# A change to a kernel

A Trainium2 kernel in raw Bass. Each change is traced through the code before it is run; then its result is given, and at the end why.

## The inputs

From the reference program:

~~~python
kernel_name = 'mk_sandwich_d1_jaxref_r4_cadaa4'
_drawn_inputs = setup_inputs
def setup_inputs(seed: int=0):
    np.random.seed(seed)
    _w = jnp.asarray
    def _L0_attn_setup():
        import math
        import jax, jax.numpy as jnp
        import numpy as np
        D_MODEL = 512
        NUM_HEADS = 16
        D_HEAD = D_MODEL // NUM_HEADS
        THETA = 10000.0
        def _rope_tables(seq_len, d_head):
            idx = jnp.arange(0, d_head, 2, dtype=jnp.float32)
            inv_freq = THETA ** (-idx / d_head)
            angles = jnp.arange(seq_len, dtype=jnp.float32)[:, None] * inv_freq[None, :]
            return (jnp.cos(angles), jnp.sin(angles))
        def _apply_rope(x, cos, sin):
            B, H, S, d = x.shape
            xp = x.reshape(B, H, S, d // 2, 2)
            xe, xo = (xp[..., 0], xp[..., 1])
            rot = jnp.stack([xe * cos - xo * sin, xe * sin + xo * cos], axis=-1)
            return rot.reshape(B, H, S, d)
        key = jax.random.key(seed)
        k_x, k_q, k_k, k_v, k_o = jax.random.split(key, 5)
        std = math.sqrt(2.0 / (D_MODEL + D_MODEL))
        x = jax.random.normal(k_x, (4, 512, D_MODEL), dtype=jnp.float32)
        Wq = jax.random.normal(k_q, (D_MODEL, D_MODEL), dtype=jnp.float32) * std
        Wk = jax.random.normal(k_k, (D_MODEL, D_MODEL), dtype=jnp.float32) * std
        Wv = jax.random.normal(k_v, (D_MODEL, D_MODEL), dtype=jnp.float32) * std
        Wo = jax.random.normal(k_o, (D_MODEL, D_MODEL), dtype=jnp.float32) * std
        return {'x': x, 'Wq': Wq, 'Wk': Wk, 'Wv': Wv, 'Wo': Wo}
    _L0_attn_in = _L0_attn_setup()
    def _L0_ffn_setup():
        import jax, jax.numpy as jnp
        import numpy as np
        E = 64
        K = 8
        D = 512
        F = 128
        FS = 128
        key = jax.random.key(seed)
        ks = jax.random.split(key, 9)
        s = 0.02
        return {'x': jax.random.normal(ks[0], (2, 256, D), jnp.float32), 'router_w': jax.random.normal(ks[1], (E, D), jnp.float32) * s, 'Wg': jax.random.normal(ks[2], (E, F, D), jnp.float32) * s, 'Wu': jax.random.normal(ks[3], (E, F, D), jnp.float32) * s, 'Wd': jax.random.normal(ks[4], (E, D, F), jnp.float32) * s, 'Wsg': jax.random.normal(ks[5], (FS, D), jnp.float32) * s, 'Wsu': jax.random.normal(ks[6], (FS, D), jnp.float32) * s, 'Wsd': jax.random.normal(ks[7], (D, FS), jnp.float32) * s, 'Wse': jax.random.normal(ks[8], (1, D), jnp.float32) * s}
    _L0_ffn_in = _L0_ffn_setup()
    _d = {'L0_attn_x': _L0_attn_in['x'], 'L0_attn_Wq': _L0_attn_in['Wq'], 'L0_attn_Wk': _L0_attn_in['Wk'], 'L0_attn_Wv': _L0_attn_in['Wv'], 'L0_attn_Wo': _L0_attn_in['Wo'], 'L0_ffn_router_w': _L0_ffn_in['router_w'], 'L0_ffn_Wg': _L0_ffn_in['Wg'], 'L0_ffn_Wu': _L0_ffn_in['Wu'], 'L0_ffn_Wd': _L0_ffn_in['Wd'], 'L0_ffn_Wsg': _L0_ffn_in['Wsg'], 'L0_ffn_Wsu': _L0_ffn_in['Wsu'], 'L0_ffn_Wsd': _L0_ffn_in['Wsd'], 'L0_ffn_Wse': _L0_ffn_in['Wse']}
    _x0 = _d['L0_attn_x']
    _d['L0_attn_x'] = jax.random.normal(jax.random.fold_in(jax.random.key(seed), 1), (4, 512, 512), dtype=_x0.dtype)
    del _x0
    return _d
def setup_inputs(seed=0):
    import zlib
    import numpy as np
    out = dict(_drawn_inputs(seed))
    spreads = {}
    factors = {}
    for name, (base, spread) in spreads.items():
        noise = np.random.default_rng([zlib.crc32(name.encode()), seed]).standard_normal(out[name].shape)
        drawn = base * np.exp(spread * noise) if base else spread * noise
        out[name] = jnp.asarray(drawn.astype(out[name].dtype))
    for name, factor in factors.items():
        out[name] = (out[name] * factor).astype(out[name].dtype)
    return out
~~~

## The kernel

This version passes the check below. Parts that the changes do not touch are left out, as marked.

~~~python
from contextlib import ExitStack
import numpy as np
import concourse.bass as bass
from concourse import mybir
FP32 = mybir.dt.float32
FP16 = mybir.dt.float16
INT32 = mybir.dt.int32
ACT = mybir.ActivationFunctionType
ALU = mybir.AluOpType
AX = mybir.AxisListType
P = 128
B, S, D = 4, 512, 512
H, DH = 16, 32
E, K, F = 64, 8, 128
THETA = 10000.0
EPS = 1e-5
TB = S // P
TILES = B * TB
DC = D // P
HG = P // DH
G = H // HG
QKV = 3 * P
GATEUP = 2 * F
MASKED = -1.0e38
SCALE = float(DH) ** -0.5
WCOLS = DC * GATEUP + D
NW = 8
XROW = D + E
HIGH = (B * S * K + E * (P - 1)) // P + 1
RING = 16
STEPPED = tuple(m for m in range(B * S // P * K) if m % 2 == 1)
DEEP = 6
TABLES = 3
COLS = HIGH + 2 * DEEP
LATE = 3
EARLY = TILES - LATE
HEAD = DEEP + 2
FILL_A = {3: 0, 4: 1, 5: 3, 6: 4, 7: 6, 8: 8, 9: 9, 10: 11, 11: 12, 12: 14}
HIDE_AFTER = {n: i - 1 for i, n in FILL_A.items()}
FILL_B = {4: 2, 6: 5, 7: 7, 9: 10, 11: 13, 12: 15}
BLOCKS = G * TB
ATT = B * BLOCKS
LEAD_PROJ = 4
LEAD_QKT = 2
ON_ACT = 3
FIRST_STEPS = [("xt", 0), ("xt", 1), ("proj", 0), ("xt", 2), ("proj", 1), ("xt", 3), ("proj", 2), ("qkt", 0),
               ("proj", 3), ("qkt", 1)]
NOWHERE = TABLES * B * S
SUM_ON_PE = tuple(i for i in range(TILES) if i not in (0, 3, 5, 8, 10, 13, 15))
ADD_AT = {i: (i - 3,) for i in range(3, TILES - 1)}
ADD_AT.update({TILES - 1: (TILES - 4, TILES - 3), TILES: (TILES - 2,), TILES + 1: (TILES - 1,)})
NORM_X_AT = (BLOCKS - 6, BLOCKS - 5, BLOCKS - 3, BLOCKS - 2)
def sandwich_kernel(nc, x, wqkv, wo, router, experts, rope, mask, ident, before, ones, upto, below,
                    steps, count, token, out):
    ctx = ExitStack()
    with ctx:
        def sb(name, shape, dtype=FP32):
            return ctx.enter_context(nc.sbuf_tensor(name, shape, dtype))
        def sem(name):
            return ctx.enter_context(nc.semaphore(name))
        x_sb = sb("x_sb", [P, TILES, D])
        attn_t = sb("attn_t", [P, TILES, G, P])
        x2_t = sb("x2_t", [P, DC, B * S])
        wo_sb = sb("wo_sb", [P, G, D])
        router_sb = sb("router_sb", [P, DC, E + 1])
        rope_sb = sb("rope_sb", [P, TB, 2 * DH])
        mask_sb = sb("mask_sb", [P, S])
        ident_sb = sb("ident_sb", [P, P])
        before_sb = sb("before_sb", [P, P])
        ones_sb = sb("ones_sb", [P, P])
        upto_sb = sb("upto_sb", [E, E])
        below_sb = sb("below_sb", [E, E])
        steps_sb = sb("steps_sb", [E, TB * B])
        count_sb = sb("count_sb", [P, HIGH + 1])
        count_h = sb("count_h", [P, HIGH], FP16)
        token_sb = sb("token_sb", [P, TILES])
        logits = sb("logits", [P, TILES, E + 1])
        stats = sb("stats", [P, TILES, 6])
        moments = sb("moments", [P, TILES, 2])
        rstd = sb("rstd", [P, TILES])
        small = sb("small", [P, 4, 8])
        top = sb("top", [P, TILES, K])
        rt = sb("rt", [P, 5, TILES])
        slot_i = sb("slot_i", [P, TILES, K], INT32)
        part_i = sb("part_i", [P, 2, TILES, K], INT32)
        low_1 = sb("low_1", [P, RING, P], FP16)
        n_col = sb("n_col", [E, 4])
        n_cmp = sb("n_cmp", [E, TILES])
        ends_i = sb("ends_i", [1, E], INT32)
        pairs_i = sb("pairs_i", [1, 2], INT32)
        weights_i = sb("weights_i", [1, COLS], INT32)
        ring_i = sb("ring_i", [1, COLS // DEEP, DEEP + 2], INT32)
        col_i = sb("col_i", [1, COLS], INT32)
        token_i = sb("token_i", [P, COLS], INT32)
        idx = sb("idx", [P, DEEP, 2], INT32)
        first_i = sb("first_i", [P, HEAD], INT32)
        big = sb("big", [P, NW * WCOLS])
        wqkv_sb = big[:, 0:DC * G * QKV].rearrange("p (c g n) -> p c g n", c=DC, g=G)
        x_t = big[:, 6144:8192].rearrange("p (c n) -> p c n", c=DC)
        qk_t = big[:, 8192:10240].rearrange("p (a o n) -> p a o n", a=2, o=2)
        w_ring = big[:, :].rearrange("p (r n) -> p r n", r=NW)
        work = sb("work", [P, 5120])
        probs = work[:, 0:2048].rearrange("p (a n) -> p a n", a=4)
        rden = work[:, 2048:2176].rearrange("p (h d) -> p h d", h=HG)
        rden_t = work[:, 2176:2304]
        roped = work[:, 3072:3584].rearrange("p (a n) -> p a n", a=2)
        rope_cos = work[:, 3584:3840]
        rope_sin = work[:, 3840:4096]
        xn = work[:, 4096:5120].rearrange("p (a n) -> p a n", a=2)
        delta = work[:, 2048:3072].rearrange("p (a n) -> p a n", a=2)
        rows_t = work[:, 1152:2176].rearrange("p (a c n) -> p a c n", a=2, c=DC)
        gate = work[:, 3200:3456].rearrange("p (a n) -> p a n", a=2)
        hidden = work[:, 3456:3712].rearrange("p (a n) -> p a n", a=2)
        hidden_t = work[:, 3712:3968].rearrange("p (a n) -> p a n", a=2)
        late_gate = work[:, 2432:2432 + LATE * F].rearrange("p (a n) -> p a n", a=LATE)
        late_hidden = work[:, 2816:2816 + LATE * F].rearrange("p (a n) -> p a n", a=LATE)
        late_turned = work[:, 768:768 + LATE * F].rearrange("p (a n) -> p a n", a=LATE)
        qkv_all = sb("qkv_all", [P, 2 * TB * QKV])
        qkv = qkv_all[:, :].rearrange("p (a t n) -> p a t n", a=2, t=TB)
        chosen = qkv_all[:, 0:1024].rearrange("p (t e) -> p t e", e=E)
        earlier = qkv_all[:, 1024:2048 + E].rearrange("p (t e) -> p t e", e=E)
        table_f = qkv_all[:, 0:HIGH]
        table_z = qkv_all[:, HIGH:2 * HIGH]
        high_1 = qkv_all[:, 1024:1024 + RING * (HIGH + 1) // 2].bitcast(FP16).rearrange("p (a n) -> p a n", a=RING)
        stepped_f = qkv_all[:, 384:384 + HIGH + 1]
        step_d = qkv_all[:, 640:640 + HIGH]
        step_at = work[:, 640:640 + TILES * K].rearrange("p (t k) -> p t k", k=K)
        slot_f = work[:, 0:P].rearrange("p (t k) -> p t k", k=K)
        part_f = work[:, P:3 * P].rearrange("p (a t k) -> p a t k", a=2, k=K)
        n_rep = qkv_all[0:E, 2496:2496 + P]
        past_end = qkv_all[0:E, 2624:2624 + HIGH]
        prob_e = wo_sb[:, 0:2, :].rearrange("p a n -> p (a n)").rearrange("p (t e) -> p t e", e=E)
        slots = wo_sb[:, 2:4, :].rearrange("p a n -> p (a n)").rearrange("p (t e) -> p t e", e=E)
        unchosen = work[:, 384:512].rearrange("p (a e) -> p a e", a=2)
        top_e = work[:, 512:512 + TILES * K].rearrange("p (t k) -> p t k", k=K)
        probs_t = x2_t[:, 0:2, :].rearrange("p c n -> p (c n)").rearrange("p (a h k n) -> p a h k n", a=2, h=HG, k=TB)
        zeros = x2_t[:, 2:4, :]
        x2_flat = x2_t[:, :, :].rearrange("p c n -> p (c n)")
        rows = [x2_t[:, q // 2, q % 2 * XROW:(q % 2 + 1) * XROW] for q in range(DEEP)]
        y_sb = [x2_t[:, DC - 1, q * D:(q + 1) * D] for q in range(DC - 1)] + \
            [x2_t[:, c, (DC - 1) * D:DC * D] for c in range(DEEP - DC + 1)]
        y_shared = attn_t[:, :, :, :].rearrange("p t g n -> p t (g n)")
# ... lines 143 to 147 left out
        def table_of(q):
            return (q + 1) % TABLES
        def sums_of(i):
            return sums[i // TB][:, i % TB, :, :]
        neg_max = sb("neg_max", [P, 4])
        den = sb("den", [P, 4])
        x2_rows = nc.dram_tensor("x2_rows", (B * S, XROW), FP32).ap()
        all_sums = nc.dram_tensor("sum_rows", (TABLES * B * S, D), FP32).ap()
        sum_rows = [all_sums[p * B * S:(p + 1) * B * S, :] for p in range(TABLES)]
        all_sums_v = all_sums.rearrange("(s t p) d -> p t s d", s=TABLES, p=P)
        ps = ctx.enter_context(nc.psum_tensor("ps", [P, 8, 512], FP32))
# ... lines 159 to 166 left out
        NIN = 14
# ... lines 168 to 172 left out
        s_eps = sem("s_eps")
        s_ln = sem("s_ln")
        s_std = sem("s_std")
        s_rstd = sem("s_rstd")
# ... lines 177 to 244 left out
        s_xg_ps = sem("s_xg_ps")
        s_xg = sem("s_xg")
# ... lines 247 to 269 left out
        def y_bank(i):
            return ps[:, 7 if i == 0 else (6, 0, 1)[i % 3], :]
        def shared_y_bank(i):
            return ps[:, {TILES - 2: 6, TILES - 1: 7}.get(i, 5), :]
        def sum_bank(i):
            return ps[:, 4 + SUM_ON_PE.index(i) % 4, :]
        block = ctx.enter_context(nc.Block())
        x_v = x.rearrange("(t p) d -> p t d", p=P)
# ... lines 278 to 280 left out
        LOADS = [(ident_sb[:, :], ident), (rope_sb[:, :, :], rope),
# ... lines 282 to 286 left out
        def every_batch(body):
            for b in range(B):
                body(b, b == B - 1)
        @block.sync
        def _(sp):
            sp.dma_start(x_sb[:, 0, :], x_v[:, 0, :]).then_inc(s_x0[0], 16)
            sp.dma_start(ident_sb[:, :], ident).then_inc(s_in[I_IDENT], 16)
            sp.dma_start(x_sb[:, 1, :], x_v[:, 1, :]).then_inc(s_x0[1], 16)
            sp.dma_start(wqkv_sb[:, :, 0, :], wqkv[:, :, 0, :]).then_inc(s_in[I_WQKV0], 16)
            for t in range(2, TB):
                sp.dma_start(x_sb[:, t, :], x_v[:, t, :]).then_inc(s_x0[t], 16)
            sp.dma_start(*LOADS[I_ROPE]).then_inc(s_in[I_ROPE], 16)
            for b in range(1, B):
                sp.dma_start(x_sb[:, b * TB:(b + 1) * TB, :], x_v[:, b * TB:(b + 1) * TB, :]).then_inc(s_xin[b], 16)
            sp.dma_start(*LOADS[I_MASK]).then_inc(s_in[I_MASK], 16)
            sp.dma_start(wqkv_sb[:, :, 1, :], wqkv[:, :, 1, :]).then_inc(s_wqkv1, 16)
            sp.dma_start(wqkv_sb[:, :, 2:G, :], wqkv[:, :, 2:G, :]).then_inc(s_in[I_WQKV], 16)
            for i in range(I_WO, len(LOADS)):
                sp.dma_start(*LOADS[i]).then_inc(s_in[i], 16)
            sp.wait_ge(s_attn, ATT)
            for r in range(NW - 1):
                sp.dma_start(w_ring[:, r, :], experts[r]).then_inc(s_wl[r], 16)
            sp.dma_start(w_ring[:, NW - 1, :], experts[E]).then_inc(s_ws, 16)
            for i in range(TILES):
                sp.wait_ge(s_x2, i + 1)
                sp.dma_start(x2_v[:, i, 0:D], xn[:, i % 2, :]).then_inc(s_x2d[i % 2], 16)
            sp.wait_ge(s_comb, TILES)
            with nc.allow_non_contiguous_dma(reason="64 weights beside each row"):
                sp.dma_start(x2_v[:, :, D:XROW], prob_e).then_inc(s_combd, 16)
            for r in range(NW - 1):
                sp.wait_ge(s_wl[r], 16)
                sp.sem_inc(s_ready, 1)
            def keep_shared(lo, hi):
                sp.wait_ge(s_sy, hi)
                sp.dma_start(sums_v[0][:, lo:hi, :], y_shared[:, lo:hi, :]).then_inc(s_ysh, 16)
            sp.wait_ge(s_scatter[0], 32)
            keep_shared(0, 6)
            keep_shared(6, EARLY)
            sp.wait_ge(s_sdn, TILES)
            sp.dma_start(w_ring[:, NW - 1, :], experts[NW - 1]).then_inc(s_wl[NW - 1], 16)
            keep_shared(EARLY, TILES)
            sp.wait_ge(s_wl[NW - 1], 16)
            sp.sem_inc(s_ready, 1)
            sp.wait_ge(s_tables, 4)
            with sp.Fori(0, E // NW - 1) as j:
                for r in range(NW):
                    end = sp.value_load(ends_i[0:1, bass.ts(j * NW + r, 1)], min_val=1, max_val=HIGH)
                    sp.wait_ge(s_dn, end)
                    sp.dma_start(w_ring[:, r, :], experts[j * NW + (r + NW)]).then_inc(s_wl[r], 16)
                    if r >= 2:
                        sp.wait_ge(s_wl[r - 2], (j + 2) * 16)
                        sp.sem_inc(s_ready, 1)
                for r in range(NW - 2, NW):
                    sp.wait_ge(s_wl[r], (j + 2) * 16)
                    sp.sem_inc(s_ready, 1)
            sp.wait_ge(s_routed, 1)
            for i in range(TILES):
                sp.dma_start(sums_of(i), all_sums_v[:, i, :, :]).then_inc(s_sums[i], 16)
            for i in range(TILES):
                sp.wait_ge(s_fin, i + 1)
                sp.dma_start(out_v[:, i, :], x_sb[:, i, :]).then_inc(s_out, 16)
            sp.wait_ge(s_out, 16 * TILES)
        @block.gpsimd
        def _(pool):
# ... lines 351 to 370 left out
                pool.wait_ge(s_rope, n + 1)
            pool.memset(zeros, 0.0).then_inc(s_zero, 1)
            pool.wait_ge(s_in[I_ROPE], 16)
            rope_tile(0, 0, 0)
            rope_tile(1, 0, 1)
            rope_tile(2, 0, 2)
            rope_tile(3, 0, 3)
            pool.wait_ge(s_zero, 1)
            pool.wait_ge(s_in[I_WQKV], 16)
            for p in range(TABLES):
                for half in range(2):
                    pool.dma_start(sums_v[p][:, 8 * half:8 * half + 8, :],
                                   zeros.rearrange("p c n -> p (c n)").rearrange("p (t n) -> p t n", n=D)).then_inc(s_scatter[p], 16)
            def batch(b, last):
                for i in range(BLOCKS - (LEAD_PROJ if last else 0)):
                    rope_tile(b * BLOCKS + (i + LEAD_PROJ), (i // TB + 1) % G, i % TB)
            every_batch(batch)
            for i in range(TILES + 4):
                if i < TILES:
                    pool.wait_ge(s_stat, i + 1)
                    pool.tensor_tensor(out=x_sb[:, i, :], in0=x_sb[:, i, :], in1=delta[:, i % 2, :],
                                       op=ALU.add).then_inc(s_x1, 1)
                if i == 0:
                    pool.memset(earlier[:, 0, :], 0.0).then_inc(s_first, 1)
                if i >= 4:
                    k = i - 4
                    pool.wait_ge(s_chosen, k + 1)
                    if k == 0:
                        pool.wait_ge(s_first, 1)
                    else:
                        pool.wait_ge(s_prefix, k)
                    pool.tensor_tensor(out=earlier[:, k + 1, :], in0=earlier[:, k, :], in1=chosen[:, k, :],
                                       op=ALU.add).then_inc(s_prefix, 1)
            def gather(q, at):
                pool.indirect_dma_start(rows[q], None, x2_rows,
                                        bass.IndirectOffsetOnAxis(ap=at, axis=0)).then_inc(s_gather[q], 16)
            def scatter(q):
                p = table_of(q)
                pool.indirect_dma_start(all_sums, bass.IndirectOffsetOnAxis(ap=idx[:, q, 1:2], axis=0), y_sb[q],
                                        None, bounds_check=last_sum, oob_is_err=False,
                                        compute_op=ALU.add).then_inc(s_scatter[p], 16)
            last_sum = pool.to_reg(TABLES * B * S - 1)
            for p in range(2):
                pool.wait_ge(s_x2d[p], 16 * (TILES // 2))
            pool.wait_ge(s_combd, 16)
            pool.wait_ge(s_tables, 4)
            full = pool.value_load(pairs_i[0:1, 0:1], min_val=(B * S * K // P + DEEP - 2) // DEEP - 1,
                                   max_val=(HIGH + DEEP - 2) // DEEP - 1)
            pool.wait_ge(s_sgu, EARLY)
            pool.wait_ge(s_head, 1)
            for t in range(DEEP + 1):
                if t >= DEEP:
                    pool.wait_ge(s_xg_ps, t - DEEP + 1)
                    pool.wait_ge(s_weight, t - DEEP + 1)
                gather(t % DEEP, first_i[:, t:t + 1])
            def pass_tile(j, c, gathers):
                t = j * DEEP + (c + 1)
                if gathers:
                    pool.wait_ge(s_idx, t)
                    pool.wait_ge(s_xg_ps, t + 1)
                    pool.wait_ge(s_weight, t + 1)
                    pool.sem_inc(s_issue, 1)
                    gather((c + 1) % DEEP, idx[:, (c + 1) % DEEP, 0:1])
                pool.wait_ge(s_y, t)
                pool.wait_ge(s_scatter[table_of(c)], (j * 2 + (c // TABLES + 2)) * 16)
                pool.sem_inc(s_issue, 1)
                scatter(c)
            with pool.Fori(0, full) as j:
                for c in range(DEEP):
                    pass_tile(j, c, True)
            for c in range(DEEP):
                pass_tile(full, c, c < 2)
            pool.wait_ge(s_y, full * DEEP + (DEEP + 1))
            pool.wait_ge(s_scatter[table_of(0)], (full * 2 + 4) * 16)
            pool.sem_inc(s_issue, 1)
            scatter(0)
            for q in range(DEEP):
                pool.wait_ge(s_gather[q], (full + (2 if q < 3 else 1)) * 16)
                pool.sem_inc(s_issue, 1)
            pool.wait_ge(s_xg_ps, full * DEEP + (DEEP + 3))
            pool.sem_inc(s_issue, 1)
            pool.wait_ge(s_weight, full * DEEP + (DEEP + 2))
            pool.sem_inc(s_issue, 1)
            for p in range(TABLES):
                pool.wait_ge(s_scatter[p], (full * 2 + (5 if p == table_of(0) else 4)) * 16)
                pool.sem_inc(s_issue, 1)
            pool.sem_inc(s_routed, 1)
        @block.scalar
        def _(act):
            eps = small[:, 0, 3:4]
            act.wait_ge(s_eps, 1)
            for t in range(TB):
                act.wait_ge(s_ln, t + 1)
                act.activation(rstd[:, t:t + 1], moments[:, t, 1:2], ACT.Sqrt, bias=eps).then_inc(s_std, 1)
            def evac_xt(b4, t, bank):
                act.wait_ge(s_xt_ps, b4 + t + 1)
                act.activation(x_t[:, :, bass.ts(t, P)], bank.rearrange("p (c n) -> p c n", c=DC),
                               ACT.Copy).then_inc(s_xt, 1)
            def evac_qkv(n, g, t, bank):
                act.wait_ge(s_qkv_ps, n + 1)
                act.activation(qkv[:, g % 2, t, :], bank[:, 0:QKV], ACT.Copy).then_inc(s_qkv, 1)
            for kind, t in FIRST_STEPS:
                if kind == "xt":
                    evac_xt(0, t, first_xt_bank[t])
                if kind == "proj":
                    evac_qkv(t, 0, t, first_qkv_bank[t])
            for b in range(1, B):
                act.wait_ge(s_ln, TB + b)
                act.activation(rstd[:, b * TB:(b + 1) * TB], moments[:, b * TB:(b + 1) * TB, 1], ACT.Sqrt, bias=eps).then_inc(s_std, 1)
            def exp(k, qt, h):
                n = (qt + 1) * P
                act.wait_ge(s_masked, k * HG + (h + 1))
                if k > 0:
                    act.wait_ge(s_turned, k * HG - (HG - 1 - h))
                    if h == 0:
                        act.wait_ge(s_rden, k)
                act.activation(probs[:, h, 0:n], s_bank[h][:, 0:n], ACT.Exp, bias=neg_max[:, h:h + 1],
                               scale=-1.0, accum_out=den[:, h:h + 1]).then_inc(s_exp, 1)
            def evac_pt(k, i, h):
                qt = i % TB
                act.wait_ge(s_turned, k * HG + (h + 1))
                act.activation(probs_t[:, i % 2, h, 0:qt + 1, :],
                               pt_bank[h % 2].rearrange("p (k n) -> p k n", k=TB)[:, 0:qt + 1, :],
                               ACT.Copy).then_inc(s_pt, 1)
            def evac_rden(k):
                act.wait_ge(s_rden_ps, k + 1)
                if k > 0:
                    act.wait_ge(s_attn, k)
                act.activation(rden_t, rden_bank, ACT.Copy).then_inc(s_rden_t, 1)
            for h in range(HG):
                exp(0, 0, h)
            def batch(b, last):
                for i in range(BLOCKS):
                    k = b * BLOCKS + i
                    evac_pt(k, i, 0)
                    evac_pt(k, i, 1)
                    if i >= BLOCKS - TB and not last:
                        evac_xt((b + 1) * TB, i % TB, qkv_bank)
                    evac_pt(k, i, 2)
                    evac_rden(k)
                    if i + 1 < BLOCKS or not last:
                        for h in range(HG):
                            exp(b * BLOCKS + (i + 1), (i + 1) % TB, h)
                    if i < BLOCKS - TB or not last:
                        evac_qkv(b * BLOCKS + (i + LEAD_PROJ), (i // TB + 1) % G, i % TB, qkv_bank)
            every_batch(batch)
            def write_row(r):
                act.wait_ge(s_nmr, r + 1)
                if r >= 2:
                    act.wait_ge(s_x2d[r % 2], 16 * (r // 2))
                    act.wait_ge(s_x2t_ps, r - 1)
                act.activation(xn[:, r % 2, :], x_sb[:, r, :], ACT.Identity, bias=small[:, r % 4, 7:8],
                               scale=small[:, r % 4, 6:7]).then_inc(s_x2, 1)
            for i in range(TILES + 3):
                if i < TILES:
                    act.wait_ge(s_var_y, i + 1)
                    act.activation(small[:, i % 4, 2:3], small[:, i % 4, 1:2], ACT.Sqrt, bias=eps).then_inc(s_std_y, 1)
                if 1 <= i <= TILES:
                    r = i - 1
                    act.wait_ge(s_var_x, r + 1)
                    act.activation(small[:, r % 4, 6:7], small[:, r % 4, 5:6], ACT.Sqrt, bias=eps).then_inc(s_std_x, 1)
                if i == 2:
                    for p in range(TABLES):
                        act.wait_ge(s_scatter[p], 32)
                if i == TILES:
                    write_row(i - 1)
                if 2 <= i < TILES + 2:
                    k = i - 2
                    act.wait_ge(s_x2t_ps, k + 1)
                    act.activation(x2_t[:, :, bass.ts(k, P)], ps[:, 2 + k % 2, :].rearrange("p (c n) -> p c n", c=DC),
                                   ACT.Copy).then_inc(s_x2t, 1)
                if i >= 3:
                    k = i - 3
                    act.wait_ge(s_log_ps, k + 1)
                    act.activation(logits[:, k, :], ps[:, 4 + k % 2, 0:E + 1], ACT.Copy).then_inc(s_log, 1)
                if 1 <= i < TILES:
                    write_row(i - 1)
            act.wait_ge(s_log, TILES)
            act.activation(rt[:, 4, :], logits[:, :, E], ACT.Exp, scale=-1.0).then_inc(s_e2, 1)
            act.wait_ge(s_neg, TILES)
            act.wait_ge(s_y_ps, TILES)
# ... lines 552 to 554 left out
            def steps_of(n):
                for m in range(n * K, (n + 1) * K):
                    if m in STEPPED:
                        if m >= RING:
                            act.wait_ge(s_one_used, m - RING + 1)
                        act.activation(high_1[:, m % RING, :], count_sb[:, :], ACT.Sign,
                                       bias=step_at[:, n, m % K:m % K + 1]).then_inc(s_step, 1)
# ... lines 562 to 571 left out
            def shared_hidden(k):
                act.wait_ge(s_sht, k + 1)
                if k < EARLY:
                    if k >= 2:
                        act.wait_ge(s_sdn, k - 1)
                    act.activation(hidden_t[:, k % 2, :], ps[:, 4, 0:P], ACT.Copy).then_inc(s_shte, 1)
                else:
                    act.activation(late_turned[:, k - EARLY, :], ps[:, 4, 0:P], ACT.Copy).then_inc(s_shte, 1)
            def shared_y(k):
                act.wait_ge(s_sdn, k + 1)
                if k == 0:
                    act.wait_ge(s_sigmoid, 1)
                act.activation(y_shared[:, k, :], shared_y_bank(k), ACT.Copy, scale=rt[:, 4, k:k + 1]).then_inc(s_sy, 1)
            def share_weights(lo, hi):
                act.wait_ge(s_e1, 1)
                act.wait_ge(s_share, 1)
                for i in range(lo, hi):
                    act.activation(prob_e[:, i, :], prob_e[:, i, :], ACT.Copy, scale=rt[:, 3, i:i + 1]).then_inc(s_comb, 1)
# ... lines 590 to 607 left out
            def turned(t, p):
                need = act.value_load(weights_i[0:1, bass.ts(t, 1)], min_val=1, max_val=E)
                act.wait_ge(s_ready, need)
                act.wait_ge(s_xg_ps, t + 1)
                act.activation(rows_t[:, p, :, :], ps[:, p, :].rearrange("p (c n) -> p c n", c=DC),
                               ACT.Copy).then_inc(s_xg, 1)
            def silu(t, p):
                act.wait_ge(s_gu, t + 1)
                act.activation(gate[:, p, :], ps[:, 2 + p, 0:F], ACT.Silu).then_inc(s_gate, 1)
# ... lines 617 to 632 left out
            with act.Fori(0, quads) as j:
                for c in range(DEEP):
                    t = j * DEEP + (c + 1)
                    turned(t + 2, (c + 1) % 2)
                    silu(t + 1, c % 2)
            act.preload_act_table(ACT.Sqrt)
            for i in range(TILES + 1):
                if i < TILES:
                    act.wait_ge(s_lnb, i + 1)
                    act.activation(rstd[:, i:i + 1], moments[:, i, 1:2], ACT.Sqrt, bias=small[:, 0, 3:4]).then_inc(s_lnf, 1)
                if i >= 1:
                    k = i - 1
                    act.wait_ge(s_lnd, k + 1)
                    total = sum_bank(k) if k in SUM_ON_PE else sums_of(k)[:, 0, :]
                    act.activation(sums_of(k)[:, 0, :], total, ACT.Identity, bias=moments[:, k, 0:1],
                                   scale=rstd[:, k:k + 1]).then_inc(s_norm, 1)
        @block.tensor
        def _(pe):
            def xt(b4, t, bank):
                pe.wait_ge(s_xn, b4 + t + 1)
                if b4 > 0:
                    pe.wait_ge(s_qkv, b4 * G + t)
                for c in range(DC):
                    mm = pe.transpose(bank[:, bass.ts(c, P)], xn[:, t % 2, bass.ts(c, P)], ident_sb[:, :])
                mm.then_inc(s_xt_ps, 1)
            def proj(n, g, t, bank, after_xt=None):
                if after_xt is not None:
                    pe.wait_ge(s_xt, after_xt + t + 1)
                else:
                    pe.wait_ge(s_qkv, n)
                for c in range(DC):
                    mm = pe.matmul(bank[:, 0:QKV], x_t[:, c, bass.ts(t, P)], wqkv_sb[:, c, g % G, :],
                                   start=(c == 0), stop=(c == DC - 1))
                mm.then_inc(s_qkv_ps, 1)
            def qkt(n, t, k):
                pe.wait_ge(s_rope, n + 1)
                if n < LEAD_QKT:
                    pe.wait_ge(s_qkv, TB - 1)
                if n > 0:
                    pe.wait_ge(s_qkt, n)
                if k is not None and k > 0:
                    pe.wait_ge(s_attn, k)
                for c in range(2):
                    mm = pe.transpose(turn_bank[:, bass.ts(c, P)], roped[:, t % 2, bass.ts(c, P)], ident_sb[:, :])
                mm.then_inc(s_qkt_ps, 1)
            def score(k, i):
# ... lines 679 to 686 left out
                for h in range(HG):
                    rows_h = slice(DH * h, DH * (h + 1))
                    mm = pe.matmul(s_bank[h][:, 0:n], qk_t[rows_h, g % 2, 0, bass.ts(qt, P)], qk_t[rows_h, g % 2, 1, 0:n],
                                   start=True, stop=True)
                mm.then_inc(s_scored, 1)
            pe.wait_ge(s_in[I_IDENT], 16)
# ... lines 693 to 703 left out
            def turn(k, i, h):
# ... lines 705 to 714 left out
                for c in range(qt + 1):
                    mm = pe.transpose(pt_bank[h % 2][:, bass.ts(c, P)], probs[:, h, bass.ts(c, P)], ident_sb[:, :])
                mm.then_inc(s_turned, 1)
            def turn_rden(k, qkts):
                pe.wait_ge(s_rden, k + 1)
                pe.wait_ge(s_qkt, qkts)
                if k > 0:
                    pe.wait_ge(s_attn, k)
                pe.transpose(rden_bank, rden[:, :, :].rearrange("p h d -> p (h d)"), ident_sb[:, :]).then_inc(s_rden_ps, 1)
            def weigh(k, i):
                g, qt = divmod(i, TB)
# ... lines 726 to 734 left out
            def project_part(i, g):
                if i == 0 and g == 0:
                    pe.wait_ge(s_qkv, ATT)
                    pe.wait_ge(s_in[I_WO], 16)
                mm = pe.matmul(y_bank(i), attn_t[:, i, g, :], wo_sb[:, g, :], start=(g == 0), stop=(g == G - 1))
                if g == G - 1:
                    mm.then_inc(s_y_ps, 1)
            def batch(b, last):
                for i in range(BLOCKS):
                    k = b * BLOCKS + i
                    turn(k, i, 0)
                    turn(k, i, 1)
                    if i + LEAD_QKT < BLOCKS or not last:
                        qkt(b * BLOCKS + (i + LEAD_QKT), (i + LEAD_QKT) % TB, k)
                    if i + 1 < BLOCKS or not last:
                        score(b * BLOCKS + (i + 1), (i + 1) % BLOCKS)
                    if i >= BLOCKS - TB and not last:
                        xt((b + 1) * TB, i % TB, qkv_bank)
                    if i == TB:
# ... lines 754 to 756 left out
                    turn_rden(k, b * BLOCKS + min(i + LEAD_QKT + 1, BLOCKS) if last else b * BLOCKS + (i + LEAD_QKT + 1))
                    if k > 0 and (i < BLOCKS - TB or not last):
                        proj(b * BLOCKS + (i + LEAD_PROJ), (i // TB + 1) % G, i % TB, qkv_bank,
                             after_xt=(b + 1) * TB if i >= BLOCKS - TB else None)
# ... lines 761 to 767 left out
            def project(i):
                if i >= 4:
                    pe.wait_ge(s_stat, i - 2)
                for g in range(G):
                    project_part(i, g)
            def turn_x2(i):
                pe.wait_ge(s_x2, i + 1)
                if i >= 2:
                    pe.wait_ge(s_x2t, i - 1)
                for c in range(DC):
                    mm = pe.transpose(ps[:, 2 + i % 2, bass.ts(c, P)], xn[:, i % 2, bass.ts(c, P)], ident_sb[:, :])
                mm.then_inc(s_x2t_ps, 1)
            def route(i):
                pe.wait_ge(s_x2t, i + 1)
                if i >= 2:
                    pe.wait_ge(s_log, i - 1)
                for c in range(DC):
                    mm = pe.matmul(ps[:, 4 + i % 2, 0:E + 1], x2_t[:, c, bass.ts(i, P)], router_sb[:, c, :],
                                   start=(c == 0), stop=(c == DC - 1))
                mm.then_inc(s_log_ps, 1)
# ... lines 788 to 803 left out
            def shared_turn(i):
                if i < EARLY:
                    pe.wait_ge(s_shid, i + 1)
                else:
                    pe.wait_ge(s_late, i - EARLY + 1)
                if i >= 1:
                    pe.wait_ge(s_shte, i)
                if i == 0:
                    pe.wait_ge(s_log, TILES)
                h = hidden[:, i % 2, :] if i < EARLY else late_hidden[:, i - EARLY, :]
                pe.transpose(ps[:, 4, 0:P], h, ident_sb[:, :]).then_inc(s_sht, 1)
            def shared_down(i):
                pe.wait_ge(s_shte, i + 1)
                if 1 <= i < TILES - 2:
                    pe.wait_ge(s_sy, i)
                h = hidden_t[:, i % 2, :] if i < EARLY else late_turned[:, i - EARLY, :]
                pe.matmul(shared_y_bank(i), h, w_ring[:, NW - 1, DC * GATEUP:WCOLS],
                          start=True, stop=True).then_inc(s_sdn, 1)
            tables = ps[:, 7, :]
            def rows_of_tile(half):
                pe.wait_ge(s_in[I_BEFORE], 16)
                pe.wait_ge(s_stat, TILES - 2 + half)
                pe.wait_ge(s_chosen, 8 * half + 8)
                mine = chosen[:, 8 * half:8 * half + 8, :].rearrange("p t e -> p (t e)")
                pe.matmul(ps[:, half, :], before_sb[:, :], mine, start=True, stop=False)
            def rows_ahead(half):
                pe.wait_ge(s_in[I_ONES], 16)
                pe.wait_ge(s_prefix, 8 * half + 8)
                ahead = earlier[:, 8 * half:8 * half + 8, :].rearrange("p t e -> p (t e)")
                pe.matmul(ps[:, half, :], ones_sb[:, :], ahead, start=False, stop=False)
            def count_rows():
                pe.wait_ge(s_in[I_ONES], 16)
                pe.wait_ge(s_prefix, TILES)
                pe.matmul(tables[0:E, 0:1], earlier[:, TILES, :], ones_sb[:, 0:1], start=True, stop=True).then_inc(s_cnt_ps, 1)
            def place_rows():
                for i in (I_UPTO, I_BELOW):
                    pe.wait_ge(s_in[i], 16)
                pe.wait_ge(s_cnt, 1)
                pe.matmul(tables[0:E, 8:9], upto_sb[:, :], n_col[:, 1:2], start=True, stop=True)
                pe.matmul(tables[0:1, 16:16 + E], n_col[:, 1:2], upto_sb[:, :], start=True, stop=True).then_inc(s_ends_ps, 1)
                for half in range(2):
                    below_8 = below_sb[:, :].rearrange("f (o e) -> f o e", o=1).broadcast_to([E, 8, E])
                    pe.matmul(ps[:, half, :], n_rep, below_8, start=False, stop=True).then_inc(s_slots_ps, 1)
            def tile_rows():
                pe.wait_ge(s_cnt, 2)
                pe.wait_ge(s_step_at, 1)
                pe.matmul(ps[0:1, 0, 0:HIGH], ones_sb[0:E, 0:1], past_end, start=True, stop=True).then_inc(s_row_ps, 1)
            def fill_table(n):
                for m in range(n * K, (n + 1) * K):
# ... lines 853 to 865 left out
                    project(i + 2)
                if i == TILES + 1:
                    turn_x2(i - 2)
                if i >= 3:
                    route(i - 3)
                if i == TILES:
                    rows_ahead(0)
                if 2 <= i <= TILES:
                    turn_x2(i - 2)
                if i == TILES - 1:
                    rows_of_tile(0)
            shared_up(0)
            count_rows()
            rows_of_tile(1)
            rows_ahead(1)
            place_rows()
            shared_up(1)
            slots_at = [pe.alloc_register(f"weights_slot{k}") for k in range(DEEP + 2)]
            def load_slots(j):
                pe.load(slots_at, ring_i[0:1, bass.ts(j, 1), :].rearrange("o j k -> o (j k)"))
            def slot_of(k):
                return pe.snap(slots_at[k], min_val=0, max_val=NW - 1)
            for i in range(1, EARLY):
                if i >= 2:
                    shared_up(i)
                shared_turn(i - 1)
                if i == 3:
                    tile_rows()
                if i in FILL_A:
                    fill_table(FILL_A[i])
                shared_down(i - 1)
                if i in FILL_B:
                    fill_table(FILL_B[i])
            def turn_rows(t, q, r):
                p = q % 2
                pe.wait_ge(s_gather[q], r)
                if not isinstance(t, int) or t >= 2:
                    pe.wait_ge(s_xg, t - 1)
                for c in range(DC):
                    mm = pe.transpose(ps[:, p, bass.ts(c, P)], rows[q][:, bass.ts(c, P)], ident_sb[:, :])
                mm.then_inc(s_xg_ps, 1)
            def up(t, p, slot):
                pe.wait_ge(s_xg, t + 1)
                for c in range(DC):
                    mm = pe.matmul(ps[:, 2 + p, 0:GATEUP], rows_t[:, p, c, :], w_ring[:, slot, c * GATEUP:(c + 1) * GATEUP],
                                   start=(c == 0), stop=(c == DC - 1))
                mm.then_inc(s_gu, 1)
            def turn_hidden(t, p):
                pe.wait_ge(s_hid, t + 1)
                pe.transpose(ps[:, 4, 0:P], hidden[:, p, :], ident_sb[:, :]).then_inc(s_ht_ps, 1)
            def down(t, p, slot):
                pe.wait_ge(s_ht, t + 1)
                pe.matmul(ps[:, 5 + p, :], hidden_t[:, p, :], w_ring[:, slot, DC * GATEUP:WCOLS],
                          start=True, stop=True).then_inc(s_dn, 1)
            pe.sem_inc(s_dn, 1)
            shared_up(13)
            shared_turn(12)
            shared_up(14)
            shared_down(12)
            pe.wait_ge(s_tables, 4)
            quads = pe.value_load(pairs_i[0:1, 1:2], min_val=(B * S * K // P + DEEP - 2) // DEEP,
                                  max_val=(HIGH + DEEP - 2) // DEEP)
            load_slots(0)
            turn_rows(0, 0, 16)
            shared_up(15)
            pe.wait_ge(s_late, 2)
            up(0, 0, slot_of(0))
            shared_turn(13)
            turn_rows(1, 1, 16)
            shared_down(13)
            shared_turn(14)
            pe.wait_ge(s_shte, TILES - 1)
            turn_hidden(0, 0)
            up(1, 1, slot_of(1))
            shared_down(14)
            pe.wait_ge(s_sy, TILES - 2)
            down(0, 0, slot_of(0))
            shared_turn(15)
            turn_rows(2, 2, 16)
            pe.wait_ge(s_late, LATE)
            shared_down(15)
            pe.wait_ge(s_sy, TILES - 1)
            with pe.Fori(0, quads) as j:
                for c in range(DEEP):
                    t = j * DEEP + (c + 1)
                    turn_rows(t + 2, (c + 3) % DEEP, (j + (1 + (c + 3) // DEEP)) * 16)
                    turn_hidden(t, (c + 1) % 2)
                    up(t + 1, c % 2, slot_of(c + 2))
                    down(t, (c + 1) % 2, slot_of(c + 1))
                load_slots(j + 1)
            for n, i in enumerate(SUM_ON_PE):
                pe.wait_ge(s_sums[i], 16)
                if n >= 4:
                    pe.wait_ge(s_norm, SUM_ON_PE[n - 4] + 1)
                for p in range(TABLES):
                    mm = pe.matmul(sum_bank(i), ident_sb[:, :], sums_of(i)[:, p, :], start=(p == 0), stop=(p == TABLES - 1))
                mm.then_inc(s_sum_ps, 1)
        @block.vector
        def _(dve):
            dve.memset(small[:, 0, 3:4], EPS).then_inc(s_eps, 1)
            def moments_of_tile(m):
                dve.bn_stats(stats[:, m, :], x_sb[:, m, :]).then_inc(s_moments, 1)
            def norm_x(b4, t):
                m = b4 + t
                if b4 > 0 or t >= 2:
                    dve.wait_ge(s_xt_ps, m - 1)
                dve.tensor_scalar(xn[:, t % 2, :], x_sb[:, m, :], moments[:, m, 0:1], rstd[:, bass.ts(m, 1)],
                                  ALU.subtract, ALU.mult).then_inc(s_xn, 1)
            def take_qkt(n, g, t):
                dve.wait_ge(s_qkt_ps, n + 1)
                dve.tensor_copy(qk_t[:, g % 2, :, bass.ts(t, P)],
                                turn_bank.rearrange("p (o n) -> p o n", o=2)).then_inc(s_qkt, 1)
            def scale_tile(t):
                dve.wait_ge(s_std, t + 1)
                dve.reciprocal(rstd[:, t:t + 1], rstd[:, t:t + 1]).then_inc(s_rstd, 1)
                dve.wait_ge(s_rstd, t + 1)
                norm_x(0, t)
            for t in range(TB):
                dve.wait_ge(s_x0[t], 16)
                moments_of_tile(t)
                dve.wait_ge(s_moments, t + 1)
                dve.bn_aggr(moments[:, t, :], stats[:, t, :]).then_inc(s_ln, 1)
                if t >= 1:
                    dve.wait_ge(s_ln, t)
                    scale_tile(t - 1)
            dve.wait_ge(s_ln, TB)
            scale_tile(TB - 1)
            for b in range(1, B):
                if b == B - 1:
                    take_qkt(0, 0, 0)
                dve.wait_ge(s_xin[b], 16)
                for m in range(b * TB, (b + 1) * TB):
                    moments_of_tile(m)
                for m in range(b * TB, (b + 1) * TB):
                    dve.wait_ge(s_moments, m + 1)
                    ins = dve.bn_aggr(moments[:, m, :], stats[:, m, :])
                ins.then_inc(s_ln, 1)
            for t in range(1, LEAD_QKT):
                take_qkt(t, 0, t)
            dve.wait_ge(s_std, TB + B - 1)
            dve.reciprocal(rstd[:, TB:TILES], rstd[:, TB:TILES]).then_inc(s_rstd, 1)
            dve.wait_ge(s_rstd, TB + 1)
            dve.wait_ge(s_ln, TB + B - 1)
            dve.wait_ge(s_in[I_MASK], 16)
            def masked(k, qt, h):
                if h == 0:
                    dve.wait_ge(s_scored, k + 1)
                n = (qt + 1) * P
                sc = s_bank[h][:, 0:n]
                dve.tensor_tensor_reduce(sc, sc, mask_sb[:, S - n:S], -SCALE, 3.0e38, ALU.add, ALU.min,
                                         neg_max[:, h:h + 1]).then_inc(s_masked, 1)
            def invert(k):
                dve.wait_ge(s_exp, (k + 1) * HG)
                if k > 0:
                    dve.wait_ge(s_rden_ps, k)
                dve.reciprocal(rden[:, :, :], den[:, :].rearrange("p (h o) -> p h o", o=1).broadcast_to([P, HG, DH])
                               ).then_inc(s_rden, 1)
            def evac_pt(k, i):
                qt, h = i % TB, HG - 1
                dve.wait_ge(s_turned, (k + 1) * HG)
                dve.tensor_copy(probs_t[:, i % 2, h, 0:qt + 1, :],
                                pt_bank[h % 2].rearrange("p (k n) -> p k n", k=TB)[:, 0:qt + 1, :]).then_inc(s_pt_dve, 1)
            def weighted(b, k, i):
                g, qt = divmod(i, TB)
                dve.wait_ge(s_av, k + 1)
                dve.tensor_tensor(out=attn_t[:, b * TB + qt, g, :], in0=av_bank, in1=rden_t,
                                  op=ALU.mult).then_inc(s_attn, 1)
            for h in range(HG):
                masked(0, 0, h)
            invert(0)
            def batch(b, last):
                for i in range(BLOCKS):
                    k = b * BLOCKS + i
                    more = i + 1 < BLOCKS or not last
                    k1, q1 = b * BLOCKS + (i + 1), (i + 1) % TB
                    if i + LEAD_QKT < BLOCKS or not last:
                        j = i + LEAD_QKT
                        take_qkt(b * BLOCKS + j, j // TB % G, j % TB)
                    if more:
                        masked(k1, q1, 0)
                        masked(k1, q1, 1)
                    evac_pt(k, i)
                    if more:
                        masked(k1, q1, 2)
                        masked(k1, q1, 3)
                    weighted(b, k, i)
                    if more:
                        invert(k1)
                    if i in NORM_X_AT and not last:
                        norm_x((b + 1) * TB, NORM_X_AT.index(i))
            every_batch(batch)
            dve.wait_ge(s_in[I_COUNT], 16)
            dve.tensor_copy(count_h[:, :], count_sb[:, 0:HIGH]).then_inc(s_own, 1)
            own = [1]
            def step(ins):
                own[0] += 1
                ins.then_inc(s_own, 1)
                dve.wait_ge(s_own, own[0])
            def mark(ins):
                own[0] += 1
                ins.then_inc(s_own, 1)
                return own[0]
            for i in range(TILES + 4):
                y_in, x_in, l_in = i < TILES, 1 <= i <= TILES, i >= 4
                r, k = i - 1, i - 4
                small_y, small_x = small[:, i % 4, :], small[:, r % 4, :]
                if y_in:
                    dve.wait_ge(s_y_ps, i + 1)
                    y_stats = mark(dve.bn_stats(stats[:, i, :], y_bank(i)))
                if l_in:
                    dve.wait_ge(s_log, k + 1)
                    tops = mark(dve.max(top[:, k, :], logits[:, k, 0:E]))
                if y_in:
                    dve.wait_ge(s_own, y_stats)
                    dve.bn_aggr(small_y[:, 0:2], stats[:, i, :]).then_inc(s_var_y, 1)
                if x_in:
                    dve.wait_ge(s_x1, r + 1)
                    x_stats = mark(dve.bn_stats(stats[:, r, :], x_sb[:, r, :]))
                if l_in:
                    dve.wait_ge(s_own, tops)
# ... lines 1086 to 1107 left out
            def highest(n):
                return top[:, :, 0:1].broadcast_to([P, TILES, n])
# ... lines 1110 to 1137 left out
            def shared_hide(i):
                dve.wait_ge(s_silu, i + 1)
                if i >= 2:
                    dve.wait_ge(s_sht, i - 1)
                bank = ps[:, 6 if i == 0 else 2 + i % 2, 0:GATEUP]
                dve.tensor_tensor(out=hidden[:, i % 2, :], in0=gate[:, i % 2, :], in1=bank[:, F:GATEUP],
                                  op=ALU.mult).then_inc(s_shid, 1)
# ... lines 1145 to 1204 left out
            def tokens(lo, hi):
                step(dve.tensor_copy(stepped_f[:, lo:hi + 1], ps[:, 7, lo:hi + 1]))
                step(dve.tensor_tensor(out=step_d[:, lo:hi], in0=stepped_f[:, lo + 1:hi + 1], in1=stepped_f[:, lo:hi],
                                       op=ALU.subtract))
                step(dve.scalar_tensor_tensor(out=table_f[:, lo:hi], in0=step_d[:, lo:hi], scalar=0.5, in1=ps[:, 6, lo:hi],
                                              op0=ALU.mult, op1=ALU.add))
                step(dve.tensor_scalar(table_z[:, lo:hi], table_f[:, lo:hi], 0.0, float(NOWHERE + 1), ALU.is_equal, ALU.mult))
                return dve.scalar_tensor_tensor(out=token_i[:, lo:hi], in0=table_f[:, lo:hi], scalar=-1.0,
                                                in1=table_z[:, lo:hi], op0=ALU.add, op1=ALU.add)
# ... lines 1214 to 1219 left out
            def shared_late(i):
                dve.wait_ge(s_silu, i + 1)
                bank = ps[:, 7 if i == TILES - 1 else 2 + i % 2, 0:GATEUP]
                dve.tensor_tensor(out=late_hidden[:, i - EARLY, :], in0=late_gate[:, i - EARLY, :], in1=bank[:, F:GATEUP],
                                  op=ALU.mult).then_inc(s_late, 1)
            def stage_gather(t, q):
                dve.tensor_scalar(idx[:, q, 0:1], token_i[:, bass.ts(t, 1)], B * S - 1, None, ALU.min).then_inc(s_idx, 1)
            def expert_of(t):
                return dve.value_load(col_i[0:1, bass.ts(t, 1)], min_val=0, max_val=E - 1)
            def weight(t, q, r):
                col = expert_of(t)
                dve.wait_ge(s_gather[q], r)
                dve.tensor_scalar(wcol[:, q % 2:q % 2 + 1], rows[q][:, D:XROW][:, bass.ts(col, 1)], 1.0, None,
                                  ALU.mult).then_inc(s_weight, 1)
            def hide(t, p):
                dve.wait_ge(s_gate, t + 1)
                dve.wait_ge(s_weight, t + 1)
                dve.scalar_tensor_tensor(out=hidden[:, p, :], in0=gate[:, p, :], scalar=wcol[:, p:p + 1],
                                         in1=ps[:, 2 + p, F:GATEUP], op0=ALU.mult, op1=ALU.mult).then_inc(s_hid, 1)
            def take_y(t, q, r):
                dve.wait_ge(s_dn, t + 2)
                dve.wait_ge(s_scatter[table_of(q)], r)
                if q == 2:
                    dve.wait_ge(s_ysh, 48)
                dve.tensor_scalar(idx[:, q, 1:2], token_i[:, bass.ts(t, 1)], table_of(q) * B * S, None, ALU.add)
                dve.tensor_scalar(y_sb[q], ps[:, 5 + q % 2, :], 1.0, None, ALU.mult).then_inc(s_y, 1)
            def take_hidden(t, p):
                dve.wait_ge(s_ht_ps, t + 1)
                dve.tensor_scalar(hidden_t[:, p, :], ps[:, 4, 0:P], 1.0, None, ALU.mult).then_inc(s_ht, 1)
# ... lines 1249 to 1271 left out
            def total_of(i):
                if i in SUM_ON_PE:
                    dve.wait_ge(s_sum_ps, SUM_ON_PE.index(i) + 1)
                    return sum_bank(i)
                y = sums_of(i)[:, 0, :]
                dve.wait_ge(s_sums[i], 16)
                step(dve.tensor_tensor(out=y, in0=y, in1=sums_of(i)[:, 1, :], op=ALU.add))
                step(dve.tensor_tensor(out=y, in0=y, in1=sums_of(i)[:, 2, :], op=ALU.add))
                return y
            for i in range(TILES + 2):
# ... lines 1282 to 1290 left out
                for k in ADD_AT.get(i, ()):
                    dve.wait_ge(s_norm, k + 1)
                    dve.tensor_tensor(out=x_sb[:, k, :], in0=x_sb[:, k, :], in1=sums_of(k)[:, 0, :],
                                      op=ALU.add).then_inc(s_fin, 1)
def _constants():
# ... lines 1296 to 1316 left out
def kernel(L0_attn_x, L0_attn_Wq, L0_attn_Wk, L0_attn_Wv, L0_attn_Wo, L0_ffn_router_w, L0_ffn_Wg, L0_ffn_Wu,
# ... lines 1318 to 1320 left out
    def chunks(w):
        w = np.asarray(w)
        return w.T.reshape(-1, P, w.shape[0]).transpose(1, 0, 2)
# ... lines 1324 to 1339 left out
    args = [nc.dram_tensor(n, a.shape, mybir.dt.from_np(a.dtype), kind="ExternalInput").ap() for n, a in arrays.items()]
    out = nc.dram_tensor("out", (B * S, D), FP32, kind="ExternalOutput").ap()
# ... lines 1342 to 1345 left out
~~~

## The check

Each version is built for the chip and then run in the instruction-level simulator with its race detector on. The run must end, and the outputs must be finite and agree with the reference within bounds. A version can fail by a data race, a semaphore race, a deadlock, NaN or inf, wrong values, a read of memory that it has not written, or a refusal by the build. The simulator fills memory that was never written with NaN and refuses most reads of bytes that still belong to an earlier tile. The race detector takes semaphore waits and drains, with what follows from them, as order. Queue order serves between TensorE's matmuls and transposes, except in the row-tile case below; on another engine it does not order a compute instruction's write after an earlier compute instruction's read, whatever the distance. It also counts as data races, when nothing orders them, two engines on one PSUM bank and 32-partition quadrant, reads included; two matmuls from different row tiles of one tiling mode into one bank and quadrant; and two Pool instructions in which different Q7 cores both read or both write the same 16 partitions, the cores being counted from each operand's start partition. A wait on an engine's compute instruction covers its earlier compute instructions. Most reads of SBUF or PSUM bytes last written under another tensor's name are refused, padding included.

## Change 1, to the kernel above

~~~diff
--- before.py
+++ after.py
@@ -46,9 +46,10 @@
 FIRST_STEPS = [("xt", 0), ("xt", 1), ("proj", 0), ("xt", 2), ("proj", 1), ("xt", 3), ("proj", 2), ("qkt", 0),
                ("proj", 3), ("qkt", 1)]
 NOWHERE = TABLES * B * S
-SUM_ON_PE = tuple(i for i in range(TILES) if i not in (0, 3, 5, 8, 10, 13, 15))
+SUM_ON_PE = tuple(i for i in range(TILES) if i not in (0, 1, 5, 10, 15))
 ADD_AT = {i: (i - 3,) for i in range(3, TILES - 1)}
 ADD_AT.update({TILES - 1: (TILES - 4, TILES - 3), TILES: (TILES - 2,), TILES + 1: (TILES - 1,)})
+UNTIL_SUMS = 14
 NORM_X_AT = (BLOCKS - 6, BLOCKS - 5, BLOCKS - 3, BLOCKS - 2)
 def sandwich_kernel(nc, x, wqkv, wo, router, experts, rope, mask, ident, before, ones, upto, below,
                     steps, count, token, out):
@@ -953,6 +954,8 @@
                     up(t + 1, c % 2, slot_of(c + 2))
                     down(t, (c + 1) % 2, slot_of(c + 1))
                 load_slots(j + 1)
+            for _ in range(UNTIL_SUMS):
+                pe.matmul(ps[:, 0, :], ident_sb[:, :], x_sb[:, 0, :], start=True, stop=True)
             for n, i in enumerate(SUM_ON_PE):
                 pe.wait_ge(s_sums[i], 16)
                 if n >= 4:
~~~

### Trace

1. The diff, hunk by hunk.
 - `SUM_ON_PE` excludes (0, 1, 5, 10, 15) instead of seven tiles. It becomes (2, 3, 4, 6, 7, 8, 9, 11, 12, 13, 14), 11 entries. It steers `sum_bank` (banks 4 to 7), `s_sums`, `s_sum_ps`, `s_norm` and `total_of`.
 - `UNTIL_SUMS = 14` is a new constant.
 - After the TensorE `Fori` come 14 matmuls into `ps[:, 0, :]`, reading `ident_sb` and `x_sb[:, 0, :]`. They have no wait and no increment.

2. Membership. TensorE produces n=0..10 on banks 4,5,6,7,4,5,6,7,4,5,6. At n=4 (tile 7) it waits `s_norm >= 3`, so tile 2, which held bank 4, has been normalised. At n=10 (tile 14) it waits `s_norm >= 9`, covering tile 8, n=6, bank 6. ScalarE picks `sum_bank(k) if k in SUM_ON_PE`, and VectorE waits `SUM_ON_PE.index(i) + 1`. Both follow the tuple. Tiles 1, 5, 10 on VectorE take the add path after `s_sums[i]`. Does a cycle form? At n=4 the norms of tiles 0 to 2 need only sums up to n=1, and at n=10 norms up to tile 8 need sums up to n=6. `ADD_AT` trails the norms. No cycle follows from the printed lines.

3. Legality of the matmuls. The output is 512 fp32 in one bank, the contraction is 128, and `start=True` resets the bank. Nobody uses the result. `ident_sb` was loaded and waited for through `s_in[I_IDENT]`. `x_sb[:, 0, :]` was last written by GpSimd under `s_x1`. TensorE gets that through `s_x2`: ScalarE's `write_row(0)` waits `s_nmr`, whose VectorE chain starts at `dve.wait_ge(s_x1, r + 1)`. The middle of that chain is left out, but TensorE's `pe.wait_ge(s_x2, i + 1)` sits on top of it.

4. Does VectorE's final write of `x_sb[:, 0, :]` overtake the 14 reads? `ADD_AT[3]` is (0,), so the add comes at trip 3. Tile 2 is now the first TensorE sum. `total_of(2)` would wait `s_sum_ps >= 1`, which is issued after the dummies, and matmuls complete in program order. The calling lines in that loop are left out. The order holds if `total_of(2)` precedes trip 3's add, which the lag of three suggests.

5. Who else uses bank 0 around the new matmuls? In the loop, `turn_rows(t + 2, (c + 3) % DEEP, ...)` writes `ps[:, p]` with p = q % 2. ScalarE reads it in `turned(t + 2, (c + 1) % 2)` by `act.activation(rows_t[:, p, :, :], ps[:, p, :]...)`.
 First trip, j=0, c=0: tile 3, q=3, bank 1. Middle trip c=3: tile 6, q=0, bank 0. Last trip, j=quads-1, c=5: t = 6·quads, tile 6·quads+2, q=2, bank 0. So ScalarE's last `turned` reads bank 0, incrementing `s_xg` to 6·quads+3.

6. Does TensorE wait for that read before the dummies? With T = 6·quads, the waits after the last `turn_rows(T+2)` are:
 - `turn_hidden(T)`: `s_hid >= T+1`. This needs `s_gate >= T+1`, from `silu(T)`, issued on ScalarE in the trip before `turned(T+2)`.
 - `up(T+1)`: `pe.wait_ge(s_xg, t + 1)` gives `s_xg >= T+2`, covering tiles through T+1, the bank 1 read, and not tile T+2.
 - `down(T)`: `s_ht >= T+1`, which follows `take_hidden(T)` and `s_hid` only.
 - `load_slots(j + 1)` is a register load with no semaphore.
 Thus `s_xg >= T+3` is never awaited before the first dummy. In the loop, the next write of the same bank would have been guarded by `pe.wait_ge(s_xg, t - 1)` in `turn_rows`; the dummies have no counterpart.

7. Could another path order it? ScalarE's `silu(T+1)` follows `turned(T+2)`, but no TensorE wait before the dummies uses its `s_gate` value. The `s_sums[i]` wait comes after the dummies. `turned(T+2)` itself waits `s_xg_ps >= T+3`, which orders it only after the transpose. The ScalarE read of bank 0, all partitions, and the TensorE write of bank 0 are therefore unordered. The PSUM page of the Trainium skill says such a pair on one bank and quadrant raises `PSUM_COLLISION`, with no arbitration, and the check counts it as a race. That the surplus tile's data is never used does not remove the accesses.

8. Remaining: the old sums use banks 4 to 7 behind `s_sums`, itself behind `s_routed`, which follows `s_y` up to T+1, so the last `take_y` and `take_hidden` are covered. The dummies' mutual rewrites of bank 0 are in TensorE queue order.

9. Weighing. The tuple change closes under its indices, and the `x_sb` read most likely closes through `s_sum_ps`. The first dummy matmul against ScalarE's last `turned` on bank 0 does not close on any printed line, for every value of `quads`. The forecast is a reported data race on PSUM bank 0.

Verdict before the run: it fails with a data race (chance of passing: 5 in 100).

### Result

The version failed with a data race.

~~~text
PsumBankConflict: PSUM bank conflict (core 0): PE WRITE(ps) and the earlier Activation READ(ps) both use PSUM bank 0, partitions 0-31, and nothing orders them: the earlier instruction is Activation instruction #1126 and engine PE is only synchronized with Activation instructions through #1125.
Prior Instruction I-3470 : ACT Activation wait:S[s_xg_ps]>=R[Activation_tmp_3467] out=[dt.float32@work_set+1152:[[5120, 128], [1, 512]]] in=[dt.float32@ps_set:[[4096, 128], [1, 512]], 0, 1, 0] func=ActivationFunctionType.Copy  update:S[s_xg]++1
Current Instruction I-8144 :  PE Matmult out=[dt.float32@ps_set:[[4096, 128], [1, 512]]] in=[dt.float32@x_sb_set:[[8192, 128], [1, 512]], dt.float32@ident_sb_set:[[128, 128], [1, 128]]] start_tensor_calc=True stop_tensor_calc=True tile_size=(128, 128) tile_position=(0, 0) 
~~~

## Trying a fix

Step 6 found it: Activation #1126 is the last `turned`, reading bank 0; PE is synchronized only through #1125, and I-8144 is a dummy matmul. The repair can supply `s_xg >= 6·quads+3`; one wait before the dummies covers all 14 and keeps them.

~~~diff
--- before.py
+++ after.py
@@ -955,4 +955,5 @@
                     down(t, (c + 1) % 2, slot_of(c + 1))
                 load_slots(j + 1)
+            pe.wait_ge(s_xg, quads * DEEP + 3)
             for _ in range(UNTIL_SUMS):
                 pe.matmul(ps[:, 0, :], ident_sb[:, :], x_sb[:, 0, :], start=True, stop=True)
~~~

The last `turned` raises `s_xg` to 6·quads+3, provided the left-out lines turn tiles 0 to 2, as the waits in `up` imply. The wait then orders that bank 0 read before every dummy. It needs only transposes TensorE has already issued and `s_ready`, which SyncE finishes without the sums, so no cycle appears. What remains is the `x_sb[:, 0, :]` write, likely ordered by `total_of(2)` through `s_sum_ps`, though its call is not printed. Chance of passing: 90 in 100.

The patched version passed the check.

The run confirms that waiting for the last `s_xg` increment removes the reported race; the patched version was not run on a chip. The patch cures the fault and keeps the tuple and all 14 dummies. It gives up only the overlap of the dummies with ScalarE's last `turned`. The forecast guessed at left-out lines for the turns of tiles 0 to 2 and the `total_of(2)` call; the pass agrees with both.

## Why change 1 failed

The deciding rule, from the check and the skill's PSUM page, is that two engines may not use one bank and 32-partition quadrant unordered, reads included. Before the change TensorE did not write bank 0 after the loop: the sums use banks 4 to 7, so the missing wait cost nothing.

A chip could be harmed if the accesses overlap in time (not run): the skill's PSUM page says the run ends in `PSUM_COLLISION`, status 1004, though the surplus rows themselves reach no output.

The trace in hindsight. The forecast before the first run was right. Step 6 decided it, and step 7 closed the other paths. Step 2 is false in "it waits `s_norm >= 9`, covering tile 8, n=6": `SUM_ON_PE[6]` is 9, so the wait is `s_norm >= 10` and covers tile 9; tile 8 is n=5. Its "norms up to tile 8 need sums up to n=6" should likewise read tile 9. Bank 6 was right, and no cycle follows. Step 4 rested on left-out calling lines, and step 3 on a partly left-out chain. The patched version passed with the same tuple and the same read of `x_sb[:, 0, :]`, which settles both doubts for the simulator.

To carry over. When filler matmuls are added after a pipelined loop, find the last access, read or write, that each other engine makes to the target bank and quadrants, surplus prefetched tiles included, and check that TensorE is ordered after it before the filler: for instance by a wait on that access's own increment, on the increment of a later compute instruction of the same engine, or on one that follows from either.
